# A change to a kernel

A Trainium2 kernel in raw Bass. Each change is traced through the code before it is run; then its result is given, and at the end why.

## The inputs

From the reference program:

~~~python
kernel_name = 'mk_sandwich_d1_jaxref_r4_5d108b'
~~~

The reference program's inputs, by name, type and shape:

~~~text
L0_attn_x: float32 [8, 2048, 256]
L0_attn_time_decay: float32 [256]
L0_attn_time_first: float32 [256]
L0_attn_time_mix_k: float32 [1, 1, 256]
L0_attn_time_mix_v: float32 [1, 1, 256]
L0_attn_time_mix_r: float32 [1, 1, 256]
L0_attn_Wk: float32 [256, 256]
L0_attn_Wv: float32 [256, 256]
L0_attn_Wr: float32 [256, 256]
L0_attn_Wo: float32 [256, 256]
L0_ffn_router_w: float32 [256, 8]
L0_ffn_w1: float32 [8, 256, 256]
L0_ffn_w2: float32 [8, 256, 256]
L0_ffn_shared_gate_up: float32 [256, 512]
L0_ffn_shared_down: float32 [256, 256]
L0_ffn_shared_gate_w: float32 [256, 1]
~~~

## The kernel

This version passes the check below. Parts that the changes do not touch are left out, as marked.

~~~python
from contextlib import ExitStack
import concourse.bass as bass
from concourse import mybir
ALU = mybir.AluOpType
ACT = mybir.ActivationFunctionType
AX_X = mybir.AxisListType.X
F32 = mybir.dt.float32
F32R = mybir.dt.float32r
BF16 = mybir.dt.bfloat16
U32 = mybir.dt.uint32
I32 = mybir.dt.int32
P = 128
TC = 512
NT = TC // P
EPS = 1e-5
EBOUND = 2.0 ** 57
CARRY = 4
BLK = 256
XW = 272
def rwkv_moe(nc, x, decay, u_in, mix_k, mix_v, mix_r, wkT, wvT, wrT, woT, router, w1, w2,
             gate_up, down, gate_w, out):
    B, T, D = x.shape
    E = w1.shape[0]
    H = D // P
    N = B * T
    NCH = N // TC
# ... lines 27 to 46 stand in the diff
        def sem(name):
            return ctx.enter_context(nc.semaphore(name))
        weh = sb("weh", [P, E * 1024], F32R)
        wel = sb("wel", [P, E * 1024], F32R)
        wqh = sb("wqh", [P, 3, 2, H, D], F32R)
        wql = sb("wql", [P, 3, 2, H, D], F32R)
        woh = sb("woh", [P, H, D], F32R)
        wol = sb("wol", [P, H, D], F32R)
        wgh = sb("wgh", [P, H, 2 * D], F32R)
        wgl = sb("wgl", [P, H, 2 * D], F32R)
# ... lines 57 to 62 left out
        h2h = sb("h2h", [P, H, TC], F32R)
        h2l = sb("h2l", [P, H, TC], F32R)
        rkh = sb("rkh", [P, H, TC], F32R)
        rkl = sb("rkl", [P, H, TC], F32R)
        shh = sb("shh", [P, H, TC], F32R)
        shl = sb("shl", [P, H, TC], F32R)
        xin = sb("xin", [P, NT, D])
        nx = sb("nx", [P, NT, D])
        kk = sb("kk", [P, H, TC])
        vv = sb("vv", [P, H, TC])
        tr = sb("tr", [P, H, TC])
        dl = sb("dl", [P, H, TC])
        al = sb("al", [P, H, TC])
        be = sb("be", [P, H, TC])
        ee = sb("ee", [P, H, TC + 1])
        st = sb("st", [P, 2, H, TC + 1])
        pc = sb("pc", [P, H])
        hf = sb("hf", [P, H, TC])
        x1 = sb("x1", [P, NT, D])
        h2n = sb("h2n", [P, NT, XW])
        ysh = sb("ysh", [P, NT, D])
        ident = sb("ident", [P, P])
# ... lines 85 to 93 left out
        mhalf = sb("mhalf", [P, NT])
        zero = sb("zero", [P, H])
        bst = sb("bst", [P, 3, NT, 6])
# ... lines 97 to 107 stand in the diff
        idx = sb("idx", [P, NT, 8], U32)
        idf = sb("idf", [P, NT, 8])
        ex = sb("ex", [P, NT, E])
# ... lines 111 to 119 stand in the diff
        posa = sb("posa", [P, 2 * NT])
# ... lines 121 to 143 stand in the diff
        pR = [PS[6], PS[4]]
# ... lines 145 to 153 left out
        def flat(t):
            return t[:, :, :].rearrange("p a t -> p (a t)")
# ... lines 156 to 159 left out
        s_const = sem("s_const")
# ... lines 161 to 171 left out
        s_bst = {n: sem(f"s_bst{n}") for n in (0, 3, 4)}
# ... lines 173 to 181 stand in the diff
        s_hl = sem("s_hl")
# ... lines 183 to 211 left out
        s_x1 = sem("s_x1")
        s_h2 = sem("s_h2")
# ... lines 214 to 217 left out
        s_ro = sem("s_ro")
        s_pl = sem("s_pl")
        s_wt = sem("s_wt")
# ... lines 221 to 227 left out
        s_shh = sem("s_shh")
# ... lines 229 to 251 stand in the diff
        s_hid = sem("s_hid")
# ... lines 253 to 255 left out
        s_ah = sem("s_ah")
# ... lines 257 to 308 stand in the diff
        bigj = [t[:, 0:E * NJ].rearrange("p (e b) -> p e b", e=E) for t in room]
        def h2n_of(m):
# ... lines 311 to 318 stand in the diff
        @block.sync
        def _(sp):
# ... lines 321 to 338 left out
            def tails():
                sp.wait_ge(s_zt, 2)
                for s in range(2):
                    sp.dma_start(d_xd[s][E * CAP:E * CAP + BLK, :].rearrange("(p j) d -> p j d", p=P), zt
# ... lines 343 to 348 stand in the diff
                    r = sp.value_load(tail[0:1, 0, e:e + 1], min_val=0, max_val=E * CAP - BLK)
                    sp.dma_start(d_xd[0][bass.ds(r, BLK), :].rearrange("(p j) d -> p j d", p=P), zt).then_inc(s_tail, 16)
                    ends.append(r)
                return ends
            def shared_tails(ends):
                for r in ends:
                    sp.dma_start(d_xs[bass.ds(r, BLK), :].rearrange("(p j) d -> p j d", p=P), zt[:, :, 0:D]).then_inc(s_tail3, 16)
# ... lines 356 to 367 stand in the diff
                if i % 2 == 0 and i // 2 < E:
                    raw = wel[:, i // 2 * 1024:(i // 2 + 1) * 1024].bitcast(F32)
# ... lines 370 to 373 left out
                                     ).then_inc(s_we, 16)
# ... lines 375 to 445 stand in the diff
            g.memset(ident[:, :], 0.0).then_inc(s_const, 1)
            g.memset(lowf[:, :], 1.0).then_inc(s_const, 1)
            pool.wait_ge(s_const, 2)
            g.affine_select(out=ident[:, :], in_=ident[:, :], compare_op=ALU.not_equal, fill=1.0,
                            base=0, pattern=[[-1, P]], channel_multiplier=1).then_inc(s_const, 1)
            g.affine_select(out=lowf[:, :], in_=lowf[:, :], compare_op=ALU.is_gt, fill=0.0,
                            base=0, pattern=[[1, P]], channel_multiplier=-1).then_inc(s_const, 1)
# ... lines 453 to 464 stand in the diff
            for e in range(E):
                last = g.memset(iotac[:, e:e + 1], float(e * CAP))
            last.then_inc(s_const, 1)
            for e in range(E):
                last = g.memset(tb[:, :, e:e + 1], float(e * CAP))
            last.then_inc(s_const, 1)
            pool.wait_ge(s_const, NCONST)
            def norm_scale(w, c, mvw, nm):
# ... lines 473 to 478 left out
                g.tensor_tensor(nb[:, w, :], nm, rstd[:, w, :], ALU.mult).then_inc(s_nb[w], 1)
            def scale_in(c):
                if c:
                    pool.wait_ge(s_nx, n(c - 1, NT, NT))
# ... lines 483 to 488 stand in the diff
                if m:
                    pool.wait_ge(s_x1, n(m - 1, NT, NT))
                g.tensor_scalar(var[:, 1, :], sq[:, 0, :], 1.0 / D, EPS, ALU.mult, ALU.add).then_inc(s_va[1], 1)
                pool.wait_ge(s_va[1], m + 1)
                g.tensor_tensor(rstd[:, 1, :], var[:, 1, :], mhalf[:, :], ALU.pow).then_inc(s_rs[1], 1)
            def scale_h2(m):
                pool.wait_ge(s_sqh, n(m, NT, NT))
                if m:
                    pool.wait_ge(s_h2, n(m - 1, NT, NT))
                g.tensor_scalar(var[:, 2, :], sq[:, 1, :], 1.0 / D, EPS, ALU.mult, ALU.add).then_inc(s_va[2], 1)
                pool.wait_ge(s_va[2], m + 1)
# ... lines 500 to 507 stand in the diff
                    k = s * NT + j
                    g.indirect_dma_start(d_xd[s], bass.IndirectOffsetOnAxis(ap=ixs[:, m % 2, k:k + 1], axis=0),
                                         h2n_of(m)[:, j, :], None).then_inc(s_sct, 16)
            def shared_scatter(m):
                pool.wait_ge(s_pl, n(m, NPL, L_IX))
                for j in range(NT):
                    pool.wait_ge(s_ys, n(m, NT, j + 1))
                    g.indirect_dma_start(d_xs, bass.IndirectOffsetOnAxis(ap=ixs[:, m % 2, j:j + 1], axis=0),
                                         ysh_of(m)[:, j, :], None).then_inc(s_scy, 16)
            scale_in(0)
            for i in range(NCH + 6):
# ... lines 519 to 526 stand in the diff
                    scale_h2(i - 4)
# ... lines 528 to 532 left out
                if 0 < i < NCH:
# ... lines 534 to 561 stand in the diff
            copy = A.copy
            def all_of(t):
                return t[:, :, :].rearrange("p a n -> p (a n)")
            A.preload_act_table_set("natural_log_exp_and_others")
# ... lines 566 to 661 left out
            def squares_h2(m):
# ... lines 663 to 666 left out
                for j in range(NT):
                    if n(m, NT, j) >= 2:
                        act.wait_ge(s_sqh, n(m, NT, j) - 1)
                    A.activation(sqo[:, 1, j % 2, :], x1[:, j, :], ACT.Square, bias=nmx[:, m % 4, j:j + 1],
                                 accum_out=sq[:, 1, j:j + 1]).then_inc(s_sqh, 1)
# ... lines 672 to 679 left out
            def r_tanh(i):
                if i:
                    act.wait_ge(s_q, i)
                for a in range(H):
                    act.wait_ge(s_pr, n(i, 2, a + 1))
                    A.activation(tr[:, a, :], pR[a][:, :], ACT.Tanh, scale=0.5).then_inc(s_tr, 1)
# ... lines 686 to 693 stand in the diff
            def gate_weight(m):
                act.wait_ge(s_ro, n(m, NRO, R_LG))
                if m:
                    act.wait_ge(s_wt, n(m - 1, NWT, W_SUM))
                A.activation(sgt[:, :], lg[:, :, E], ACT.Exp, scale=-1.0).then_inc(s_sg, 1)
# ... lines 699 to 705 stand in the diff
                A.activation(be[:, :, :], be[:, :, :], ACT.Ln).then_inc(s_ln, 1)
                act.wait_ge(s_ln, i + 1)
                A.activation(be[:, :, :], be[:, :, :], ACT.Exp, scale=-1.0).then_inc(s_r0, 1)
# ... lines 709 to 737 left out
            for i in range(NCH + 5):
# ... lines 739 to 789 left out
                    experts_high(EORDER[6:E])
# ... lines 791 to 801 stand in the diff
                    copy(xTh[t % 2], PS[t % 2][:, :]).then_inc(s_xh, 1)
# ... lines 803 to 809 stand in the diff
                    A.activation(sil[u % 3], hidB[u % 3][:, :], ACT.Silu).then_inc(s_sil, 1)
                    act.wait_ge(s_sil, u + 1)
# ... lines 812 to 826 stand in the diff
            temp = (al, be, ee)
            def mix(i):
                dve.wait_ge(s_wld[i // 2], 32)
                src = flat(stage[i // 2])[:, (i % 2) * H * D:(i % 2 + 1) * H * D]
# ... lines 831 to 964 left out
            def route(m):
# ... lines 966 to 973 left out
                V.tensor_reduce(lg[:, :, :], parts.rearrange("p j s e -> p j e s"), AX_X, ALU.add).then_inc(s_ro, 1)
                dve.wait_ge(s_ro, n(m, NRO, R_LG))
                for j in range(NT):
# ... lines 977 to 983 stand in the diff
                last.then_inc(s_ro, 1)
                dve.wait_ge(s_ro, n(m, NRO, R_IDX))
                V.tensor_copy(idf[:, :, :], idx[:, :, :]).then_inc(s_ro, 1)
                dve.wait_ge(s_ro, n(m, NRO, R_IDF))
                experts = iota8[:, :].unsqueeze(1).to_broadcast([P, NT, E])
# ... lines 989 to 1000 stand in the diff
                dve.wait_ge(s_pl, n(m, NPL, L_POS))
                V.tensor_tensor(tb[:, :, :], tb[:, :, :],
                                pRK[:, 2 * NT * E:2 * (NT + 1) * E].rearrange("p (s e) -> p s e", s=2), ALU.add
                                ).then_inc(s_pl, 1)
                V.tensor_tensor(pm[:, :, :, :], mm[:, :, :, :], pos[:, :, :, :], ALU.mult).then_inc(s_pl, 1)
                dve.wait_ge(s_pl, n(m, NPL, L_PM))
                V.tensor_reduce(posa[:, :], pm[:, :, :, :].rearrange("p s j e -> p (s j) e"), AX_X, ALU.add
                                ).then_inc(s_pl, 1)
                dve.wait_ge(s_pl, n(m, NPL, L_POSA))
                if m >= 2:
# ... lines 1011 to 1025 stand in the diff
                if m >= 2:
# ... lines 1027 to 1039 stand in the diff
                dve.wait_ge(s_tr, n(i, 2, 2))
                V.scalar_tensor_tensor(out=dl[:, :, :], in0=tr[:, :, :], scalar=1.0, in1=dl[:, :, :],
                                       op0=ALU.add, op1=ALU.mult).then_inc(s_q, 1)
# ... lines 1043 to 1086 left out
            centred(0, flat(dl)[:, 0:H * D].rearrange("p (a n) -> p a n", a=H))
            dve.wait_ge(s_const, NCONST)
# ... lines 1089 to 1095 stand in the diff
            low_part(all_of(wgl), flat(tr), all_of(wgh))
            dve.wait_ge(s_wh, 6)
            low_part(all_of(wdl), flat(dl)[:, 0:H * D], all_of(wdh))
# ... lines 1099 to 1166 left out
            def experts_of(h):
                V.tensor_reduce(tbf[:, 0, h, :], big[h], AX_X, ALU.add).then_inc(s_tb, 1)
                dve.wait_ge(s_tb, n(h, NTB, 7))
                V.tensor_tensor(big[h], big[h], wstep[:, h, :].unsqueeze(1).to_broadcast([P, NBP, E]), ALU.mult
                                ).then_inc(s_tb, 1)
# ... lines 1172 to 1218 stand in the diff
                if t == 7:
                    ends_of(1)
                if t == 9:
                    experts_of(1)
# ... lines 1223 to 1229 stand in the diff
                        dve.wait_ge(s_hid, t - 1)
# ... lines 1231 to 1255 stand in the diff
            def transposes(src, a, bank, done):
                for j in range(NT):
                    ins = nc.tensor.transpose(bank[a][:, j * P:(j + 1) * P], src[:, j, a * P:(a + 1) * P], ident[:, :])
# ... lines 1259 to 1271 left out
            def tokens_product(bank, half, hi, lo, wh, wl):
                for j in (2 * half, 2 * half + 1):
                    at = slice(j * P, (j + 1) * P)
# ... lines 1275 to 1340 left out
            for i in range(NCH + 5):
# ... lines 1342 to 1394 left out
                if on(i - 3):
                    free((i - 5, s_ys, NT, 4), (i - 4, s_hs, 2, 1), (i - 4, s_h2l, 2, 1))
                    T2(i - 3, 0)
# ... lines 1398 to 1412 stand in the diff
# ... lines 1413 to 1418 left out
                for f in range(2):
                    todo = []
                    for a in range(H):
                        at = slice(a * D, (a + 1) * D)
# ... lines 1423 to 1427 left out
            def block_out(w, e):
# ... lines 1429 to 1433 left out
                for j in range(2):
                    todo = []
                    for f in range(2):
                        at = slice(f * D + j * P, f * D + (j + 1) * P)
# ... lines 1438 to 1442 left out
            for t in range(NB + 3):
                if t < NB:
                    block_in(t)
                if 0 <= t - 1 < NB:
                    if t == 1:
# ... lines 1448 to 1454 stand in the diff
_VECTORS = ["L0_attn_time_decay", "L0_attn_time_first", "L0_attn_time_mix_k", "L0_attn_time_mix_v",
# ... lines 1456 to 1476 left out
~~~

## The check

Each version is built for the chip and then run in the instruction-level simulator with its race detector on. The run must end, and the outputs must be finite and agree with the reference within bounds. A version can fail by a data race, a semaphore race, a deadlock, NaN or inf, wrong values, a read of memory that it has not written, or a refusal by the build. The simulator fills memory that was never written with NaN and refuses most reads of bytes that still belong to an earlier tile.

## Change 1, to the kernel above

~~~diff
--- before.py
+++ after.py
@@ -27,20 +27,23 @@
     assert D == 256 and E == 8 and T == CARRY * TC
     RW = E + 2
     CAP = N + BLK
+    C_W, C_POS, C_TOK, C_EXT = D, D + 2, D + 3, D + 4
+    NEXT = XW - C_EXT
+    SKIP = 2.0
     NF = N // BLK
     NB1 = NF + E - 1
     NB = 2 * NB1
     NBP = NB1 + 1
+    NX = NYB = 12
+    LY = 5
+    NPR = 4
+    NPAIR = (NB1 + 1) // 2
     NJ = N // BLK
     x_v = x.rearrange("b (c j p) d -> (b c) p j d", j=NT, p=P)
-    d_x1 = nc.dram_tensor("d_x1", [N, D], F32).ap()
-    x1_a = d_x1.rearrange("(c j p) d -> c p j d", j=NT, p=P)
-    x1_c = d_x1.rearrange("(c p j) d -> c p (j d)", j=NT, p=P)
-    out_c = out.rearrange("b (c p j) d -> (b c) p (j d)", j=NT, p=P)
+    out_r = out.rearrange("b t d -> (b t) d")
     d_xd = [nc.dram_tensor(f"d_xd{s}", [E * CAP + BLK, XW], F32).ap() for s in range(2)]
     d_xs = nc.dram_tensor("d_xs", [E * CAP + BLK, D], F32).ap()
-    NSINK = E + NB1 - NF + 1
-    d_y = nc.dram_tensor("d_y", [N + 1 + NSINK * BLK, D], F32).ap()
+    d_ys = nc.dram_tensor("d_ys", [E * CAP + BLK, D], F32).ap()
     with ExitStack() as ctx:
         def sb(name, shape, dt=F32):
             return ctx.enter_context(nc.sbuf_tensor(name, shape, dt))
@@ -97,11 +100,11 @@
         mv = sb("mv", [P, 3, NT, 2])
         sq = sb("sq", [P, 2, NT])
         sqo = sb("sqo", [P, 2, 2, D], BF16)
-        var = sb("var", [P, 5, NT])
+        var = sb("var", [P, 3, NT])
         nmn = sb("nmn", [P, 2, NT])
         nmx = sb("nmx", [P, 4, NT])
-        rstd = sb("rstd", [P, 5, NT])
-        nb = sb("nb", [P, 5, NT])
+        rstd = sb("rstd", [P, 3, NT])
+        nb = sb("nb", [P, 3, NT])
         wom = sb("wom", [P, H])
         lg = sb("lg", [P, NT, RW])
         top = sb("top", [P, NT, 8])
@@ -111,9 +114,7 @@
         pw = sb("pw", [P, NT, E])
         ssum = sb("ssum", [P, 2, 2, NT])
         mm = sb("mm", [P, 2, NT, E], BF16)
-        m12 = sb("m12", [P, NT, E], BF16)
         pm = sb("pm", [P, 2, NT, E])
-        cwt = sb("cwt", [P, NT, E])
         pos = sb("pos", [P, 2, NT, E])
         tb = sb("tb", [P, 2, E])
         sgt = sb("sgt", [P, NT])
@@ -121,23 +122,22 @@
         ixs = sb("ixs", [P, 2, 2 * NT], U32)
         toki = sb("toki", [P, NT], I32)
         tok = sb("tok", [P, NT])
-        sinki = sb("sinki", [P, 2, E], I32)
-        tabo = sb("tabo", [P, 2, NBP])
-        cwb = sb("cwb", [P, 8, 2])
-        ixb = sb("ixb", [P, 8, 2], U32)
+        ext = sb("ext", [P, 2, NT, NEXT])
+        sqw = sb("sqw", [P, NPR, 4])
+        varw = sb("varw", [P, NPR, 4])
+        rsw = sb("rsw", [P, NPR, 4])
+        mh4 = sb("mh4", [P, 4])
         cnt = sb("cnt", [P, 2, E])
         nbk = sb("nbk", [P, 2, E])
         cum = sb("cum", [P, 2, E])
         wstep = sb("wstep", [P, 2, E])
         ones8 = sb("ones8", [P, E])
         tabx = sb("tabx", [P, 2, NBP], I32)
-        tabe = sb("tabe", [P, 2, NBP], I32)
         tabp = sb("tabp", [P, 2, NBP], I32)
         tail = sb("tail", [P, 2, E], I32)
         ioti = sb("ioti", [P, NBP], I32)
         iotb = sb("iotb", [P, NBP])
         iot2 = sb("iot2", [P, NBP])
-        iot3 = sb("iot3", [P, NBP])
         PS = [ctx.enter_context(nc.psum_tensor(f"PS{i}", [P, TC], F32)) for i in range(8)]
         pK = [PS[1], PS[0]]
         pV = [PS[1], PS[0]]
@@ -173,9 +173,11 @@
         s_mv = {n: sem(f"s_mv{n}") for n in (0, 3, 4)}
         s_sqo = sem("s_sqo")
         s_sqh = sem("s_sqh")
-        s_va = [sem(f"s_va{n}") for n in range(5)]
-        s_rs = [sem(f"s_rs{n}") for n in range(5)]
-        s_nb = [sem(f"s_nb{n}") for n in range(5)]
+        s_va = [sem(f"s_va{n}") for n in range(3)]
+        s_rs = [sem(f"s_rs{n}") for n in range(3)]
+        s_nb = [sem(f"s_nb{n}") for n in range(3)]
+        s_ex = sem("s_ex")
+        s_exc = sem("s_exc")
         s_nx = sem("s_nx")
         s_T1 = sem("s_T1")
         s_hh = sem("s_hh")
@@ -229,23 +231,19 @@
         s_shl = sem("s_shl")
         s_dn = sem("s_dn")
         s_ys = sem("s_ys")
-        s_st1 = sem("s_st1")
         s_scy = sem("s_scy")
-        s_hz = sem("s_hz")
-        s_sink = sem("s_sink")
         s_sct = sem("s_sct")
         s_zt = sem("s_zt")
         s_tb = sem("s_tb")
         s_tb0 = sem("s_tb0")
-        s_tok = sem("s_tok")
         s_tab = sem("s_tab")
         s_tail = sem("s_tail")
         s_tail2 = sem("s_tail2")
         s_tail3 = sem("s_tail3")
-        s_xb = [sem(f"s_xb{i}") for i in range(4)]
-        s_tl = sem("s_tl")
-        s_yo = [sem(f"s_yo{i}") for i in range(6)]
-        s_yl = [sem(f"s_yl{i}") for i in range(6)]
+        s_tail4 = sem("s_tail4")
+        s_xb = [sem(f"s_xb{i}") for i in range(NX)]
+        s_yo = [sem(f"s_yo{i}") for i in range(NYB)]
+        s_yl = [sem(f"s_yl{i}") for i in range(NYB)]
         s_Tx = sem("s_Tx")
         s_xh = sem("s_xh")
         s_xl = sem("s_xl")
@@ -257,52 +255,43 @@
         s_al2 = sem("s_al2")
         s_yp = sem("s_yp")
         s_y = sem("s_y")
-        s_cx = [sem(f"s_cx{i}") for i in range(4)]
         s_cen = sem("s_cen")
-        s_res = sem("s_res")
-        s_out = [sem(f"s_out{i}") for i in range(5)]
-        R_LG, R_TOP, R_EX, R_IDX, R_IDF, R_MM, R_M12 = range(1, 8)
-        NRO = 7
-        L_POS, L_TB, L_PM, L_POSA, L_IX, L_DST = range(1, 7)
-        NPL = 6
-        W_SUM, W_CWT, W_SG, W_CW = range(2, 6)
-        NWT = 5
-        NCONST = 15
+        s_sqw = sem("s_sqw")
+        s_vaw = sem("s_vaw")
+        s_rsw = sem("s_rsw")
+        s_back = sem("s_back")
+        s_fin = sem("s_fin")
+        R_LG, R_TOP, R_EX, R_IDX, R_IDF, R_MM = range(1, 7)
+        NRO = 6
+        L_POS, L_TB, L_PM, L_POSA, L_IX, L_P2, L_DST = range(1, 8)
+        NPL = 7
+        W_SUM, W_SG, W_CW = range(2, 5)
+        NWT = 4
+        NCONST = 16
         NCN = 4
         def n(c, per, k):
             return c * per + k
         def rows(t):
             return flat(t).rearrange("p (j d) -> p j d", j=NT)
-        xb = [flat(t)[:, 0:2 * XW].rearrange("p (j d) -> p j d", j=2) for t in (kk, vv, tr, dl)]
+        old = [t[:, :, :, :, :].rearrange("p q s a n -> p (q s a n)").bitcast(F32) for t in (wqh, wql)]
+        old += [flat(t).bitcast(F32) for t in (wgh, wgl)]
+        xb = [old[i // 5][:, i % 5 * 2 * XW:(i % 5 + 1) * 2 * XW] for i in range(10)] + [t[:, 0:2 * XW] for t in old[2:4]]
+        xb = [t.rearrange("p (j d) -> p j d", j=2) for t in xb]
         sil = [flat(t)[:, i * 2 * D:(i + 1) * 2 * D] for t, i in ((al, 0), (be, 0), (al, 1))]
         hidB, outB = PS[2:5], PS[5:8]
         zt = ee[:, :, :].rearrange("p a t -> p (a t)")[:, 0:2 * XW].rearrange("p (j d) -> p j d", j=2)
-        yb = [t[:, i:i + 2, :] for i in (0, 2) for t in (xin, nx, x1)]
-        NYB = len(yb)
-        NYL = [(NB1 - i + NYB - 1) // NYB for i in range(NYB)]
-        assert NYB == 6
+        yb = [flat(t)[:, i * 2 * D:(i + 1) * 2 * D].rearrange("p (j d) -> p j d", j=2)
+              for i in range(2) for t in (kk, vv, tr, dl, nx, x1)]
+        assert len(xb) == NX and len(yb) == NYB
+        xk = [flat(t)[:, i * 2 * D:(i + 1) * 2 * D].rearrange("p (j d) -> p j d", j=2) for t in (ysh, xin) for i in range(2)]
         xTh = [hTh[:, 0, 0:TC], rkh[:, 0, :]]
         xTl = [hTl[:, 0, 0:TC], rkl[:, 0, :]]
         aTh = [h2h[:, 0, :], shh[:, 0, :], h2h[:, 1, :]]
         aTl = [h2l[:, 0, :], shl[:, 0, :], h2l[:, 1, :]]
         w1h = [shh[:, 1, :], rkh[:, 1, :]]
         w1l = [shl[:, 1, :], rkl[:, 1, :]]
-        old = [wqh[:, i, :, :, :] for i in range(3)] + [wql[:, i, :, :, :] for i in range(3)]
-        old = [t.rearrange("p s a n -> p (s a n)").bitcast(F32) for t in old]
-        old += [flat(t).bitcast(F32) for t in (wgh, wgl, h2h, h2l, rkh, rkl, shh, shl)]
-        NS, NY, AHEAD = 14, 6, 4
-        NXG = 6
-        stC = st[:, :, :, :].rearrange("p k a t -> p (k a t)")
-        xC = old[0:8] + [stC[:, i * NT * D:(i + 1) * NT * D] for i in range(2)]
-        xC += [ee[:, :, :].rearrange("p a t -> p (a t)")[:, 0:NT * D], flat(hf), flat(ysh), flat(h2n)[:, 0:NT * D]]
-        xC += [t[:, i * NT * D:(i + 1) * NT * D].bitcast(F32) for t in (weh, wel) for i in range(E)] + old[12:14]
-        assert len(xC) == NCH and NS + 3 * NXG == NCH
-        yC = [flat(t) for t in (tr, dl, al, be)] + old[8:10]
-        oC = [flat(t) for t in (xin, nx, x1, kk, vv)]
-        NO = len(oC)
         tbf = flat(hf)[:, 0:4 * NBP].rearrange("p (k s b) -> p k s b", k=2, s=2)
         stf = st[:, :, :, :].rearrange("p k a t -> p (k a t)")
-        y_v = d_y[1:N + 1, :].rearrange("(c p j) d -> c p (j d)", j=NT, p=P)
         h2x = stf[:, 0:NT * XW].rearrange("p (j d) -> p j d", j=NT)
         room = (flat(al), flat(h2n))
         big = [t[:, 0:E * NBP].rearrange("p (b e) -> p b e", e=E) for t in room]
@@ -311,8 +300,8 @@
             return h2x if m == NCH - 1 else h2n[:, :, :]
         def ysh_of(m):
             return xin[:, :, :] if m == NCH - 1 else ysh[:, :, :]
-        def rest_of(c):
-            return 0 if c < NS else 1 + (c - NS) // NXG
+        def landed(w):
+            return s_yo[w % NYB], 32 * (w // NYB + 1)
         def on(c):
             return 0 <= c < NCH
         block = ctx.enter_context(nc.Block())
@@ -343,6 +332,8 @@
                                  ).then_inc(s_tail, 16)
                 sp.dma_start(d_xs[E * CAP:E * CAP + BLK, :].rearrange("(p j) d -> p j d", p=P), zt[:, :, 0:D]
                              ).then_inc(s_tail3, 16)
+                sp.dma_start(d_ys[E * CAP:E * CAP + BLK, :].rearrange("(p j) d -> p j d", p=P), zt[:, :, 0:D]
+                             ).then_inc(s_tail4, 16)
                 sp.wait_ge(s_tab, 1)
                 ends = []
                 for e in range(E):
@@ -356,12 +347,7 @@
             def tail_2(e):
                 r = sp.value_load(tail[0:1, 1, e:e + 1], min_val=0, max_val=E * CAP - BLK)
                 sp.dma_start(d_xd[1][bass.ds(r, BLK), :].rearrange("(p j) d -> p j d", p=P), zt).then_inc(s_tail2, 16)
-            sp.wait_ge(s_hz, 1)
-            for k in range(0, NSINK, 2):
-                w = min(2, NSINK - k)
-                at = N + 1 + k * BLK
-                sp.dma_start(d_y[at:at + w * BLK, :].rearrange("(p j) d -> p j d", p=P),
-                             flat(hf)[:, 0:2 * w * D].rearrange("p (j d) -> p j d", d=D)).then_inc(s_sink, 16)
+                sp.dma_start(d_ys[bass.ds(r, BLK), :].rearrange("(p j) d -> p j d", p=P), zt[:, :, 0:D]).then_inc(s_tail4, 16)
             sp.wait_ge(s_wl, NP)
             sp.dma_start(x1[:, :, :], x_v[0]).then_inc(s_xr, 16)
             for i in range(NCH + 4):
@@ -375,71 +361,49 @@
                 if 0 < i < NCH:
                     sp.wait_ge(s_nx, n(i - 1, NT, NT))
                     sp.dma_start(xin[:, :, :], x_v[i]).then_inc(s_x, 16)
-                if on(i - 4):
-                    sp.wait_ge(s_x1, n(i - 4, NT, NT))
-                    sp.dma_start(x1_a[i - 4], x1[:, :, :]).then_inc(s_st1, 16)
                 if 0 < i - 3 < NCH:
-                    sp.wait_ge(s_st1, 16 * (i - 3))
                     sp.wait_ge(s_h2, n(i - 3 - 1, NT, NT))
                     sp.dma_start(x1[:, :, :], x_v[i - 3]).then_inc(s_xr, 16)
             ends = tails()
-            sp.wait_ge(s_tab, 5)
+            sp.wait_ge(s_tab, 3)
             sp.wait_ge(s_sct, 16 * 2 * NT * NCH)
             sp.wait_ge(s_tail, 16 * (E + 2))
-            sp.wait_ge(s_sink, 16 * ((NSINK + 1) // 2))
-            sp.wait_ge(s_st1, 16 * NCH)
             first_row = {}
             def load_block(b):
-                if b >= 4:
-                    sp.wait_ge(s_Tx, b - 3)
-                    sp.wait_ge(s_tl, 2 * (b - 3))
+                if b >= NX:
+                    sp.wait_ge(*landed(b - NX))
                 s = b // NB1
                 r = sp.value_load(tabx[0:1, s, b % NB1:b % NB1 + 1], min_val=0, max_val=E * CAP)
-                first_row[b % 3] = r
-                sp.dma_start(xb[b % 4], d_xd[s][bass.ds(r, BLK), :].rearrange("(p j) d -> p j d", p=P)
-                             ).then_inc(s_xb[b % 4], 16)
-            def load_shared(b):
-                if b >= NYB:
-                    sp.wait_ge(s_yo[b % NYB], 32 * (b // NYB))
-                sp.dma_start(yb[b % NYB], d_xs[bass.ds(first_row[b % 3], BLK), :].rearrange("(p j) d -> p j d", p=P)
-                             ).then_inc(s_yl[b % NYB], 16)
-            def load_rest(c):
-                sp.dma_start(xC[c], x1_c[c]).then_inc(s_cx[rest_of(c)], 16)
-            for b in range(NB):
+                first_row[b % (LY + 1)] = r
+                sp.dma_start(xb[b % NX], d_xd[s][bass.ds(r, BLK), :].rearrange("(p j) d -> p j d", p=P)
+                             ).then_inc(s_xb[b % NX], 16)
+            def load_result(w):
+                if w >= NYB:
+                    sp.wait_ge(*landed(w - NYB))
+                rows_in = d_xs if w < NB1 else d_ys
+                sp.dma_start(yb[w % NYB], rows_in[bass.ds(first_row[w % (LY + 1)], BLK), :].rearrange("(p j) d -> p j d", p=P)
+                             ).then_inc(s_yl[w % NYB], 16)
+            for b in range(NB + LY):
                 if b == NB1:
-                    sp.wait_ge(s_tab, 9)
+                    sp.wait_ge(s_tab, 5)
                     sp.wait_ge(s_tail2, 16 * E)
-                load_block(b)
+                if b < NB:
+                    load_block(b)
                 if b == 1:
                     shared_tails(ends)
                 if 3 <= b < 3 + E:
                     tail_2(b - 3)
-                if b == 3 + E + 7:
-                    sp.wait_ge(s_tail2, 16 * E)
-                    sp.wait_ge(s_tab, 9)
-                if 0 <= b - 2 < NB1:
-                    if b == 2:
+                if b >= LY:
+                    if b == LY:
                         sp.wait_ge(s_scy, 16 * NT * NCH)
                         sp.wait_ge(s_tail3, 16 * (E + 1))
-                    load_shared(b - 2)
-                if b >= 8 and b % 3 == 0 and b // 3 - 3 < NS:
-                    load_rest(b // 3 - 3)
-            sp.wait_ge(s_yp, NB)
-            for c in range(NS, NCH):
-                load_rest(c)
-            for i in range(NYB):
-                sp.wait_ge(s_yo[i], 32 * ((NB - i + NYB - 1) // NYB))
-            for c in range(NCH + AHEAD):
-                if c < NCH:
-                    if c >= NY:
-                        sp.wait_ge(s_res, n(c - NY, NT, NT))
-                    sp.dma_start(yC[c % NY], y_v[c]).then_inc(s_yl[c % NY], 16)
-                if c >= AHEAD:
-                    m = c - AHEAD
-                    sp.wait_ge(s_res, n(m, NT, NT))
-                    sp.dma_start(out_c[m], oC[m % NO]).then_inc(s_out[m % NO], 16)
-            for i in range(NO):
-                sp.wait_ge(s_out[i], 16 * ((NCH - i + NO - 1) // NO))
+                    if b - LY == NB1:
+                        sp.wait_ge(s_tail4, 16 * (E + 1))
+                        for w in range(NB1 - NYB, NB1):
+                            sp.wait_ge(*landed(w))
+                    load_result(b - LY)
+            for w in range(NB - NYB, NB):
+                sp.wait_ge(*landed(w))
         @block.gpsimd
         def _(pool):
             g = nc.gpsimd
@@ -453,12 +417,12 @@
             g.memset(rwf[:, :, :], 0.0).then_inc(s_const, 1)
             g.memset(mhalf[:, :], -0.5).then_inc(s_const, 1)
             g.memset(zero[:, :], 0.0).then_inc(s_const, 1)
-            g.memset(hf[:, :, :], 0.0).then_inc(s_hz, 1)
+            g.memset(mh4[:, :], -0.5).then_inc(s_const, 1)
+            g.memset(ext[:, :, :, :], 0.0).then_inc(s_const, 1)
             g.memset(oneb[:, :], 1.0).then_inc(s_const, 1)
             g.memset(ones8[:, :], 1.0).then_inc(s_const, 1)
             g.iota(ioti[:, :], [[1, NBP]], base=0, channel_multiplier=0).then_inc(s_const, 1)
-            g.iota(toki[:, :], [[P, NT]], base=1, channel_multiplier=1).then_inc(s_const, 1)
-            g.iota(sinki[:, :, :], [[1, 2], [BLK, E]], base=N + 1, channel_multiplier=2).then_inc(s_const, 1)
+            g.iota(toki[:, :], [[P, NT]], base=0, channel_multiplier=1).then_inc(s_const, 1)
             for e in range(E):
                 last = g.memset(iota8[:, e:e + 1], float(e))
             last.then_inc(s_const, 1)
@@ -483,6 +447,7 @@
                 if c >= 4:
                     pool.wait_ge(s_sqh, n(c - 4, NT, NT))
                     pool.wait_ge(s_nb[2], c - 3)
+                    pool.wait_ge(s_ex, n(c - 4, 2, 2))
                 norm_scale(0, c, mv[:, 0, :, :], nmx[:, c % 4, :])
             def scale_o(m):
                 pool.wait_ge(s_sqo, n(m, NT, NT))
@@ -500,8 +465,16 @@
                 g.tensor_tensor(rstd[:, 2, :], var[:, 2, :], mhalf[:, :], ALU.pow).then_inc(s_rs[2], 1)
                 pool.wait_ge(s_rs[2], m + 1)
                 g.tensor_tensor(nb[:, 2, :], nmx[:, m % 4, :], rstd[:, 2, :], ALU.mult).then_inc(s_nb[2], 1)
+                if m >= 2:
+                    pool.wait_ge(s_exc, m - 1)
+                g.tensor_tensor(ext[:, m % 2, :, 0], var[:, 2, :], rstd[:, 2, :], ALU.mult).then_inc(s_ex, 1)
+                g.tensor_copy(ext[:, m % 2, :, 1], nmx[:, m % 4, :]).then_inc(s_ex, 1)
             def scatter(m, s):
-                pool.wait_ge(s_h2, n(m, NT, NT))
+                if s == 0:
+                    pool.wait_ge(s_h2, n(m, NT, NT))
+                    pool.wait_ge(s_ex, n(m, 2, 2))
+                    g.tensor_copy(h2n_of(m)[:, :, C_EXT:XW], ext[:, m % 2, :, :]).then_inc(s_exc, 1)
+                    pool.wait_ge(s_exc, m + 1)
                 pool.wait_ge(s_pl, n(m, NPL, L_DST))
                 pool.wait_ge(s_wt, n(m, NWT, W_CW))
                 for j in range(NT):
@@ -519,8 +492,9 @@
                 if i == NCH + 3:
                     pool.wait_ge(s_rkh, NCH)
                     pool.wait_ge(s_rkl, NCH)
-                    g.memset(zt[:, :, 0:D + E], 0.0).then_inc(s_zt, 1)
-                    g.tensor_copy(zt[:, :, D + E:XW], sinki[:, :, :]).then_inc(s_zt, 1)
+                    g.memset(zt, 0.0).then_inc(s_zt, 1)
+                    pool.wait_ge(s_zt, 1)
+                    g.memset(zt[:, :, C_POS:C_TOK + 1], SKIP).then_inc(s_zt, 1)
                 if on(i - 4):
                     scale_o(i - 4)
                 if i - 4 == NCH - 1:
@@ -534,28 +508,36 @@
                     scale_in(i)
                 if on(i - 6):
                     shared_scatter(i - 6)
-            for w in range(NB):
-                pool.wait_ge(s_tl, 2 * (w + 1))
+            def rows_at(w, j, col):
+                return bass.IndirectOffsetOnAxis(ap=xb[w % NX][:, j, col:col + 1].bitcast(U32), axis=0)
+            def sums_out(w):
                 pool.wait_ge(s_y, 2 * (w + 1))
-                if w < NB1:
-                    for j in range(2):
-                        g.indirect_dma_start(d_y, bass.IndirectOffsetOnAxis(ap=ixb[:, w % 8, j:j + 1], axis=0),
-                                             yb[w % NYB][:, j, :], None).then_inc(s_yo[w % NYB], 16)
-                else:
-                    if w == NB1:
-                        for i in range(NYB):
-                            pool.wait_ge(s_yo[i], 32 * ((NB1 - i + NYB - 1) // NYB))
-                    for j in range(2):
-                        g.indirect_dma_start(d_y, bass.IndirectOffsetOnAxis(ap=ixb[:, w % 8, j:j + 1], axis=0),
-                                             yb[w % NYB][:, j, :], None, compute_op=ALU.add).then_inc(s_yo[w % NYB], 16)
-            for c in range(NCH):
-                w = 3 + c % 2
-                pool.wait_ge(s_sqo, n(NCH + c, NT, NT))
-                if c >= 2:
-                    pool.wait_ge(s_res, n(c - 2, NT, NT))
-                g.tensor_scalar(var[:, w, :], sq[:, c % 2, :], 1.0 / D, EPS, ALU.mult, ALU.add).then_inc(s_va[w], 1)
-                pool.wait_ge(s_va[w], c // 2 + 1)
-                g.tensor_tensor(rstd[:, w, :], var[:, w, :], mhalf[:, :], ALU.pow).then_inc(s_rs[w], 1)
+                for j in range(2):
+                    g.indirect_dma_start(d_ys, rows_at(w, j, C_POS), yb[w % NYB][:, j, :], None,
+                                         bounds_check=E * CAP - 1, oob_is_err=False).then_inc(s_yo[w % NYB], 16)
+            def last_scale(q):
+                many = min(2, NB1 - 2 * q)
+                at = slice(0, 2 * many)
+                pool.wait_ge(s_sqw, 2 * (2 * q + many))
+                if q >= NPR:
+                    pool.wait_ge(s_fin, 4 * (q - NPR + 1))
+                g.tensor_scalar(varw[:, q % NPR, at], sqw[:, q % NPR, at], 1.0 / D, EPS, ALU.mult, ALU.add).then_inc(s_vaw, 1)
+                pool.wait_ge(s_vaw, q + 1)
+                g.tensor_tensor(rsw[:, q % NPR, at], varw[:, q % NPR, at], mh4[:, at], ALU.pow).then_inc(s_rsw, 1)
+            def tokens_out(v):
+                w = NB1 + v
+                pool.wait_ge(s_fin, 2 * (v + 1))
+                for j in range(2):
+                    g.indirect_dma_start(out_r, rows_at(w, j, C_TOK), yb[w % NYB][:, j, :], None,
+                                         bounds_check=N - 1, oob_is_err=False).then_inc(s_yo[w % NYB], 16)
+            for w in range(NB1):
+                sums_out(w)
+            for q in range(NPAIR + 1):
+                if q < NPAIR:
+                    last_scale(q)
+                for v in (2 * q - 2, 2 * q - 1):
+                    if 0 <= v < NB1:
+                        tokens_out(v)
         @block.scalar
         def _(act):
             A = nc.scalar
@@ -686,8 +668,6 @@
             def gate(m):
                 if m:
                     act.wait_ge(s_shl, n(m - 1, 2, 2))
-                else:
-                    act.wait_ge(s_sink, 16 * ((NSINK + 1) // 2))
                 for f in range(H):
                     act.wait_ge(s_gt, n(m, 2, f + 1))
                     A.activation(hf[:, f, :], pG[f][:, :], ACT.Silu).then_inc(s_hs, 1)
@@ -699,7 +679,7 @@
             def routed_exps(m):
                 act.wait_ge(s_ro, n(m, NRO, R_EX))
                 if m:
-                    act.wait_ge(s_wt, n(m - 1, NWT, W_CWT))
+                    act.wait_ge(s_wt, n(m - 1, NWT, W_CW))
                 A.activation(pw[:, :, :], ex[:, :, :], ACT.Exp).then_inc(s_pw, 1)
             def reciprocal(i):
                 act.wait_ge(s_den, i + 1)
@@ -791,11 +771,21 @@
                 if on(i - 5):
                     shared_out(i - 5)
             A.preload_act_table(ACT.Silu)
-            act.wait_ge(s_tab, 5)
-            for t in range(NB + 1):
+            act.wait_ge(s_tab, 3)
+            def last_squares(v):
+                w, q, k = NB1 + v, v // 2, v % 2
+                if q >= NPR:
+                    act.wait_ge(s_vaw, q - NPR + 1)
+                act.wait_ge(s_y, 2 * (w + 1))
+                for j in range(2):
+                    if 2 * v + j >= 2:
+                        act.wait_ge(s_sqw, 2 * v + j - 1)
+                    A.activation(sqo[:, 0, j, :], yb[w % NYB][:, j, :], ACT.Square,
+                                 accum_out=sqw[:, q % NPR, 2 * k + j:2 * k + j + 1]).then_inc(s_sqw, 1)
+            for t in range(NB + 4):
                 if t < NB:
                     if t == NB1:
-                        act.wait_ge(s_tab, 9)
+                        act.wait_ge(s_tab, 5)
                     act.wait_ge(s_Tx, t + 1)
                     if t >= 2:
                         act.wait_ge(s_hid, t - 1)
@@ -803,7 +793,7 @@
                     base = act.value_load(tabp[0:1, t // NB1, t % NB1:t % NB1 + 1], min_val=0, max_val=(E - 1) * 1024)
                     copy(w1h[t % 2], weh[:, bass.ds(base, H * D)]).then_inc(s_w1h, 1)
                 u = t - 1
-                if u >= 0:
+                if 0 <= u < NB:
                     act.wait_ge(s_hid, u + 1)
                     if u >= 3:
                         act.wait_ge(s_al2, u - 2)
@@ -812,15 +802,8 @@
                     if u >= 3:
                         act.wait_ge(s_yp, u - 2)
                     copy(aTh[u % 3], sil[u % 3]).then_inc(s_ah, 1)
-            for c in range(NCH):
-                act.wait_ge(s_yl[c % NY], 16 * (NYL[c % NY] + c // NY + 1))
-                if c >= 2:
-                    act.wait_ge(s_va[3 + c % 2], c // 2)
-                for j in range(NT):
-                    at = slice(j * D, (j + 1) * D)
-                    act.wait_ge(s_sqo, n(NCH + c, NT, j) - 1)
-                    A.activation(sqo[:, 0, j % 2, :], yC[c % NY][:, at], ACT.Square, accum_out=sq[:, c % 2, j:j + 1]
-                                 ).then_inc(s_sqo, 1)
+                if t - 4 >= NB1:
+                    last_squares(t - 4 - NB1)
         @block.vector
         def _(dve):
             V = nc.vector
@@ -977,7 +960,7 @@
                     last = V.max(top[:, j, :], lg[:, j, 0:E])
                 last.then_inc(s_ro, 1)
                 dve.wait_ge(s_ro, n(m, NRO, R_TOP))
-                V.tensor_tensor(ex[:, :, :], lg[:, :, 0:E], top[:, :, 0:1].to_broadcast([P, NT, E]), ALU.subtract
+                V.tensor_tensor(ex[:, :, :], top[:, :, :], top[:, :, 0:1].to_broadcast([P, NT, E]), ALU.subtract
                                 ).then_inc(s_ro, 1)
                 for j in range(NT):
                     last = V.max_index(idx[:, j, :], top[:, j, :], lg[:, j, 0:E])
@@ -989,12 +972,7 @@
                 V.tensor_tensor(mm[:, 0, :, :], experts, idf[:, :, 0:1].to_broadcast([P, NT, E]), ALU.is_equal)
                 V.tensor_tensor(mm[:, 1, :, :], experts, idf[:, :, 1:2].to_broadcast([P, NT, E]), ALU.is_equal
                                 ).then_inc(s_ro, 1)
-                dve.wait_ge(s_ro, n(m, NRO, R_MM))
-                V.tensor_tensor(m12[:, :, :], mm[:, 0, :, :], mm[:, 1, :, :], ALU.add).then_inc(s_ro, 1)
             def place(m):
-                if m:
-                    dve.wait_ge(s_pl, n(m - 1, NPL, L_DST))
-                    V.tensor_scalar(tok[:, :], tok[:, :], float(TC), None, ALU.add).then_inc(s_tok, 1)
                 dve.wait_ge(s_rk, m + 1)
                 V.tensor_tensor(pos[:, :, :, :], pRK[:, 0:2 * NT * E].rearrange("p (s j e) -> p s j e", s=2, j=NT),
                                 tb[:, :, :].unsqueeze(2).to_broadcast([P, 2, NT, E]), ALU.add).then_inc(s_pl, 1)
@@ -1011,15 +989,13 @@
                     dve.wait_ge(s_sct, 16 * 2 * NT * (m - 1))
                     dve.wait_ge(s_scy, 16 * NT * (m - 1))
                 V.tensor_copy(ixs[:, m % 2, :], posa[:, :]).then_inc(s_pl, 1)
-                if m:
-                    dve.wait_ge(s_tok, m)
                 if 0 < m < NCH - 1:
                     dve.wait_ge(s_sct, 16 * 2 * NT * m)
                 elif m:
                     dve.wait_ge(s_num, NCH)
                     dve.wait_ge(s_den, NCH)
-                V.tensor_tensor(h2n_of(m)[:, :, D + E:XW], m12[:, :, :], tok[:, :].unsqueeze(2).to_broadcast([P, NT, E]), ALU.mult
-                                ).then_inc(s_pl, 1)
+                V.tensor_copy(h2n_of(m)[:, :, C_POS].bitcast(U32), posa[:, NT:2 * NT]).then_inc(s_pl, 1)
+                V.tensor_scalar(h2n_of(m)[:, :, C_TOK].bitcast(U32), tok[:, :], float(m * TC), None, ALU.add).then_inc(s_pl, 1)
             def weights(m):
                 dve.wait_ge(s_pw, m + 1)
                 dve.wait_ge(s_sg, m + 1)
@@ -1027,13 +1003,12 @@
                     dve.wait_ge(s_ys, n(m - 2, NT, NT))
                 V.tensor_reduce(ssum[:, m % 2, 0, :], pw[:, :, :], AX_X, ALU.add).then_inc(s_wt, 1)
                 V.tensor_scalar(ssum[:, m % 2, 1, :], sgt[:, :], 1.0, None, ALU.add).then_inc(s_wt, 1)
-                V.tensor_tensor(cwt[:, :, :], m12[:, :, :], pw[:, :, :], ALU.mult).then_inc(s_wt, 1)
                 dve.wait_ge(s_wt, n(m, NWT, W_SUM))
                 V.reciprocal(ssum[:, m % 2, :, :], ssum[:, m % 2, :, :]).then_inc(s_wt, 1)
                 dve.wait_ge(s_wt, n(m, NWT, W_SG))
                 if 0 < m < NCH - 1:
                     dve.wait_ge(s_sct, 16 * 2 * NT * m)
-                V.tensor_tensor(h2n_of(m)[:, :, D:D + E], cwt[:, :, :], ssum[:, m % 2, 0, :].unsqueeze(2).to_broadcast([P, NT, E]),
+                V.tensor_tensor(h2n_of(m)[:, :, C_W:C_W + 2], pw[:, :, 0:2], ssum[:, m % 2, 0, :].unsqueeze(2).to_broadcast([P, NT, 2]),
                                 ALU.mult).then_inc(s_wt, 1)
             def gated(i):
                 dve.wait_ge(s_num, i + 1)
@@ -1089,7 +1064,6 @@
             V.tensor_copy(iotb[:, :], ioti[:, :]).then_inc(s_prep, 1)
             V.tensor_copy(tok[:, :], toki[:, :]).then_inc(s_prep, 1)
             V.tensor_scalar(iot2[:, :], ioti[:, :], float(BLK), None, ALU.mult).then_inc(s_tb0, 1)
-            V.tensor_scalar(iot3[:, :], ioti[:, :], float(BLK), -(NF - 1.0) * BLK, ALU.mult, ALU.add).then_inc(s_tb0, 1)
             dve.wait_ge(s_wh, 4)
             low_part(all_of(wol), x1[:, 0:2, :].rearrange("p j d -> p (j d)"), all_of(woh))
             dve.wait_ge(s_wh, 5)
@@ -1172,47 +1146,44 @@
                 dve.wait_ge(s_tb, n(h, NTB, 8))
             def starts_of(h):
                 V.tensor_reduce(tbf[:, 1, h, :], big[h], AX_X, ALU.add).then_inc(s_tb, 1)
-                V.scalar_tensor_tensor(out=tabo[:, h, :], in0=tbf[:, 0, h, :], scalar=E - 0.5, in1=iot3[:, :],
-                                       op0=ALU.is_ge, op1=ALU.mult).then_inc(s_tab, 1)
                 dve.wait_ge(s_tb, n(h, NTB, 9))
                 V.tensor_tensor(tbf[:, 1, h, :], tbf[:, 1, h, :], iot2[:, :], ALU.add).then_inc(s_tb, 1)
-                V.tensor_scalar(tabe[:, h, :], tbf[:, 0, h, :], float(E - 1), None, ALU.min).then_inc(s_tab, 1)
                 V.tensor_scalar(tabp[:, h, :], tbf[:, 0, h, :], float(E - 1), 1024.0, ALU.min, ALU.mult).then_inc(s_tab, 1)
                 dve.wait_ge(s_tb, n(h, NTB, 10))
                 V.tensor_scalar(tabx[:, h, :], tbf[:, 1, h, :], float(E * CAP), None, ALU.min).then_inc(s_tab, 1)
             NTB = 9
             dve.wait_ge(s_shl, n(NCH - 1, 2, 2))
             dve.wait_ge(s_tb, 1)
-            dve.wait_ge(s_tb0, 2)
+            dve.wait_ge(s_tb0, 1)
             blocks_of(0)
             ends_of(0)
             experts_of(0)
             starts_of(0)
-            dve.wait_ge(s_tab, 5)
-            dve.wait_ge(s_st1, 16 * NCH)
-            def ends(t):
-                e = dve.value_load(tabe[0:1, t // NB1, t % NB1:t % NB1 + 1], min_val=0, max_val=E - 1)
-                if t >= 8:
-                    dve.wait_ge(s_yo[(t - 8) % NYB], 32 * ((t - 8) // NYB + 1))
-                V.tensor_copy(cwb[:, t % 8, :], xb[t % 4][:, :, bass.ds(e + D, 1)].rearrange("p j o -> p (j o)")
-                              ).then_inc(s_tl, 1)
-                V.tensor_scalar(ixb[:, t % 8, :], xb[t % 4][:, :, bass.ds(e + (D + E), 1)].rearrange("p j o -> p (j o)"),
-                                tabo[:, t // NB1, t % NB1:t % NB1 + 1], None, ALU.add).then_inc(s_tl, 1)
+            dve.wait_ge(s_tab, 3)
             def y_out(w):
                 dve.wait_ge(s_yp, w + 1)
-                if w < NB1:
-                    dve.wait_ge(s_yl[w % NYB], 16 * (w // NYB + 1))
-                else:
-                    dve.wait_ge(s_yo[w % NYB], 32 * (w // NYB))
+                dve.wait_ge(s_yl[w % NYB], 16 * (w // NYB + 1))
+                col = C_W + w // NB1
                 for j in range(2):
                     t = yb[w % NYB][:, j, :]
-                    part = outB[w % 3][:, j * D:(j + 1) * D]
-                    if w < NB1:
-                        V.scalar_tensor_tensor(out=t, in0=part, scalar=cwb[:, w % 8, j:j + 1], in1=t, op0=ALU.mult,
-                                               op1=ALU.add).then_inc(s_y, 1)
-                    else:
-                        V.tensor_scalar(t, part, cwb[:, w % 8, j:j + 1], None, ALU.mult).then_inc(s_y, 1)
-            for t in range(NB + 3):
+                    V.scalar_tensor_tensor(out=t, in0=outB[w % 3][:, j * D:(j + 1) * D], scalar=xb[w % NX][:, j, col:col + 1],
+                                           in1=t, op0=ALU.mult, op1=ALU.add).then_inc(s_y, 1)
+            def back(v):
+                w = NB1 + v
+                if v >= 4:
+                    dve.wait_ge(s_fin, 2 * (v - 3))
+                for j in range(2):
+                    V.tensor_scalar(xk[v % 4][:, j, :], xb[w % NX][:, j, 0:D], xb[w % NX][:, j, C_EXT:C_EXT + 1], xb[w % NX][:, j, C_EXT + 1:C_EXT + 2],
+                                    ALU.mult, ALU.subtract).then_inc(s_back, 1)
+            def final(v):
+                w, q, k = NB1 + v, v // 2, v % 2
+                dve.wait_ge(s_rsw, q + 1)
+                dve.wait_ge(s_back, 2 * (v + 1))
+                for j in range(2):
+                    t = yb[w % NYB][:, j, :]
+                    V.scalar_tensor_tensor(out=t, in0=t, scalar=rsw[:, q % NPR, 2 * k + j:2 * k + j + 1],
+                                           in1=xk[v % 4][:, j, :], op0=ALU.mult, op1=ALU.add).then_inc(s_fin, 1)
+            for t in range(NB + 6):
                 if t == 5:
                     dve.wait_ge(s_sct, 16 * 2 * NT * NCH)
                     blocks_of(1)
@@ -1223,7 +1194,7 @@
                 if t == 11:
                     starts_of(1)
                 if t == NB1:
-                    dve.wait_ge(s_tab, 9)
+                    dve.wait_ge(s_tab, 5)
                 if t < NB:
                     dve.wait_ge(s_xh, t + 1)
                     if t >= 2:
@@ -1231,25 +1202,18 @@
                     V.tensor_tensor(xTl[t % 2], PS[t % 2][:, :], xTh[t % 2].bitcast(F32), ALU.subtract).then_inc(s_xl, 1)
                     base = dve.value_load(tabp[0:1, t // NB1, t % NB1:t % NB1 + 1], min_val=0, max_val=(E - 1) * 1024)
                     V.tensor_copy(w1l[t % 2], wel[:, bass.ds(base, H * D)]).then_inc(s_w1l, 1)
-                    ends(t)
                 u = t - 1
                 if 0 <= u < NB:
                     dve.wait_ge(s_ah, u + 1)
                     if u >= 3:
                         dve.wait_ge(s_yp, u - 2)
                     V.tensor_tensor(aTl[u % 3], sil[u % 3], aTh[u % 3].bitcast(F32), ALU.subtract).then_inc(s_al2, 1)
-                if t >= 3:
+                if 0 <= t - 3 < NB:
                     y_out(t - 3)
-            for c in range(NCH):
-                w = 3 + c % 2
-                dve.wait_ge(s_cx[rest_of(c)], 16 * (NXG if c >= NS else NS))
-                if c >= NO:
-                    dve.wait_ge(s_out[c % NO], 16 * (c // NO))
-                dve.wait_ge(s_rs[w], c // 2 + 1)
-                for j in range(NT):
-                    at = slice(j * D, (j + 1) * D)
-                    V.scalar_tensor_tensor(out=oC[c % NO][:, at], in0=yC[c % NY][:, at], scalar=rstd[:, w, j:j + 1],
-                                           in1=xC[c][:, at], op0=ALU.mult, op1=ALU.add).then_inc(s_res, 1)
+                if 0 <= t - 3 - NB1 < NB1:
+                    back(t - 3 - NB1)
+                if t - 6 >= NB1:
+                    final(t - 6 - NB1)
         @block.tensor
         def _(pe):
             mm_ = nc.tensor.matmul
@@ -1398,15 +1362,15 @@
                     free((i - 1, s_tr, 2, 2), (i - 4, s_pl, NPL, L_TB), (i - 4, s_h2l, 2, 2))
                     T2(i - 3, 1)
             pe.wait_ge(s_wl, NP + E)
-            pe.wait_ge(s_tab, 5)
+            pe.wait_ge(s_tab, 3)
             def block_in(t):
-                pe.wait_ge(s_xb[t % 4], 16 * (t // 4 + 1))
+                pe.wait_ge(s_xb[t % NX], 16 * (t // NX + 1))
                 if t >= 2:
                     pe.wait_ge(s_xl, t - 1)
                 for a in range(H):
                     for j in range(2):
                         ins = nc.tensor.transpose(PS[t % 2][:, a * D + j * P:a * D + (j + 1) * P],
-                                                  xb[t % 4][:, j, a * P:(a + 1) * P], ident[:, :])
+                                                  xb[t % NX][:, j, a * P:(a + 1) * P], ident[:, :])
                 ins.then_inc(s_Tx, 1)
             def block_hidden(u):
                 pe.wait_ge(s_w1h, u + 1)
@@ -1448,7 +1412,7 @@
                         pe.wait_ge(s_ys, n(NCH - 1, NT, NT))
                     block_hidden(t - 1)
                 if t - 3 == NB1:
-                    pe.wait_ge(s_tab, 9)
+                    pe.wait_ge(s_tab, 5)
                 if t >= 3:
                     e = pe.value_load(tabp[0:1, (t - 3) // NB1, (t - 3) % NB1:(t - 3) % NB1 + 1], min_val=0, max_val=(E - 1) * 1024)
                     block_out(t - 3, e)
~~~

### Trace

1. Hunks in order.
- Shapes: adds C_W=256, C_POS=258, C_TOK=259, C_EXT=260, NEXT=12, NX=NYB=12, LY=5; d_x1 and d_y go, d_ys arrives.
- SBUF tensors: drops m12, cwt, tabo, tabe, iot3, cwb, ixb and sinki; adds ext, sqw, varw, rsw, mh4.
- Semaphores: 12 each of s_xb, s_yo, s_yl; s_ex, s_exc, s_tail4, s_sqw, s_vaw, s_rsw, s_back, s_fin added; the s_st1, s_sink, s_tl, s_cx, s_res, s_out group removed; constants renumbered.
- Aliases: xb moves into wqh/wql/wgh/wgl, yb into kk, vv, tr, dl, nx, x1, xk into ysh/xin.
- Sync: d_ys tails, new load loop. Gpsimd: ext, SKIP, sums_out, last_scale, tokens_out. Scalar: last_squares. Vector: route, place, weights, y_out, back, final. Tensor: modulus NX, s_tab 3/5.

2. Sizes. The old assert `NS + 3 * NXG == NCH` gives NCH = 32, so N = 16384, NF = 64, NB1 = 71, NB = 142, NPAIR = 36. wqh holds 3·2·2·256 = 3072 words; five slots of 544 need 2720. wgh holds 1024. Each yb source is 1024 words, two slots of 512. The SBUF tensor list shrinks: ext costs 384 bytes, while tabo and tabe alone return 1152. Semaphores rise by about seven net; the full total is not printed.

3. Constant counts. NCONST: sinki leaves, mh4 and ext come, 15 → 16. s_tb0 now has only iot2, and the wait is 1. s_tab: one for tail plus tabp and tabx gives 3, then 5; the old 5 and 9 fit the same split with four tables. NRO = 6, NPL = 7 (POS, TB, PM, POSA, IX, P2, DST) and NWT = 4 (sum, +1, reciprocal, CW) each match their increments.

4. Is xb free when block 0 loads? Sync waits `s_tab, 3` and all s_sct. Vector passes `dve.wait_ge(s_shl, n(NCH - 1, 2, 2))` before it makes the tables, so the gate/up products that read wgh/wgl are finished; the last scatter implies the last projections through wqh/wql. yb is first filled at b = 5, after `s_scy` reached its total. xk in ysh/xin is written by back only after y_out(71) waited s_yl, which follows that wait. Closed.

5. Row meaning. Routing now exponentiates sorted `top - top0`; the sum over eight is unchanged and `pw[:, :, 0:2]` are the two chosen weights, read through `col = C_W + w // NB1`. C_POS is the second choice's row as U32, so sums_out puts first result plus shared row into d_ys exactly where d_xd[1] holds that token. C_TOK is tok + m·512 from base 0. The ext columns hold var·rstd, which is the standard deviation, and nmx = −mean; back computes h·std − nmx = x. The algebra holds. All 272 columns are written: 0–255, 256–257, 258, 259, 260–271.

6. Padding rows. Could an unwritten or wrong row be reached? zt is zero with 2.0 in columns 258–259; read as U32 that is 0x40000000, above both bounds, so the scatter skips it with oob_is_err False. The partial block's end in d_ys is zeroed by tail_2 at the second choice's counts, and spare blocks read E·CAP, zeroed in tails(). s_tail4 gets 1 + 8 increments and is waited at 16·9 before any d_ys load. Tail rows are disjoint from scattered rows, since CAP = N + BLK leaves 256 rows past any count.

7. Does ext have ordering gaps? scale_h2(m) waits `s_exc, m - 1` from m = 2, freeing the slot used by scatter(m−2). scale_in(c) reuses nmx[c%4] only after s_ex reaches 2(c−3). scatter(m, 0) copies ext after s_h2 and s_ex, then waits s_exc before its DMA. The line that issues scatter is left out; if scatter(i−5) is issued in iteration i, s_exc(m−2) precedes scale_h2(m) at i = m+4. The writer of h2n behind s_h2 is also left out, but it must itself respect the previous scatter since it overwrites columns 0–255.

8. act's pw wait moves to W_CW, the last read of pw. weights(m−1) reaches it after `s_sct` for chunks below m−1, which depends on earlier scatters and not on pw of chunk m. No cycle there.

9. Block loop, first trips: load_block(0..4), then b = 5 loads block 5 and result 0. first_row has six places; b−5 and b differ modulo 6. b = 12 waits landed(0) = s_yo[0] ≥ 32, met by sums_out(0), which needs y_out(0) only. Slot reuse at b also covers Tensor and Vector reads, because the scatter follows s_y, and for later blocks s_fin.

10. Middle trip: b = 76 waits all of w = 59..70 landed before load_result(71). Blocks to 76 and results to 70 are already loaded, and y_out(70) needs t = 73. At b = 83 the wait is landed(71), that is tokens_out(0). Pool runs last_scale(1) first, needing squares of v = 3 (w = 74), issued by act at t = 78. Block 78 and result 77 were queued by b = 82, so no cycle forms. In general the need is w + 7 against a blocked load at w + 12.

11. Vector against act and pool: final(0) at t = 77 needs s_rsw 1, hence squares of v = 1 at act t = 76, hence y_out(72) at t = 75. final(2) at t = 79 needs act t = 78, y_out(74) at t = 77. For q = 4, last_scale waits s_fin 4 and last_squares waits s_vaw 1, both long past.

12. Last trips: v = 70 is alone in q = 35: many = 1, columns 0–1, s_sqw 142. act runs to t = 145, giving v = 70; Vector runs to t = 147, final(70). tokens_out covers 69 (none for 71) and 68, 70; sync waits the last twelve slots.

13. Races on yb and DRAM. Squares read yb before s_sqw → s_rsw → final's in-place write; xk reuse waits `2 * (v - 3)`. s_yo, s_yl and s_xb have one transfer generation per slot in flight, which the Trainium skill asks for, and the two scatters of one slot are waited at the full 32. d_ys loads follow all landed sums. x1's reload loses s_st1, but the store is gone and s_h2 covers its readers. gate(0) loses s_sink together with the hf memset.

14. Operands: back's two pointer scalars are both F32; Vector's PSUM input is single; the index views are four-byte. GpSimd touches only SBUF. No fault has been found. The riskiest new access is the reuse of xb, which still supplies weights, ext and scatter indices late; `sp.wait_ge(*landed(b - NX))` closes it. Residual doubt lies in the left-out scatter placement and the semaphore total. The forecast is a pass.

Verdict before the run: it passes the check (chance of passing: 80 in 100).

### Result

The version passed the check. It also gave the right result on a Trainium2 chip.

## Why change 1 passed

A near version failed with a data race:

~~~text
RaceCondition: Single-core race (core 0)
WRITE(ysh) without proper synchronization with prior op READ(ysh) which is DVE instruction #2480, but this WRITE is only synchronized with DVE instructions through #2474.
Prior Instruction I-21081 : DVE TensorScalarPtr wait:S[s_back]>=2 out=[dt.float32@x1_set+512:[[1024, 128], [1, 256]]] in=[dt.float32@x1_set+512:[[1024, 128], [1, 256]], dt.float32@rsw_set:[[16, 128], [1, 1]], dt.float32@ysh_set:[[1024, 128], [1, 256]]] op0=AluOpType.mult reverse0=False op1=AluOpType.add reverse1=False apply_transpose=False is_tensor_scalar_addr=False is_scalar_tensor_tensor=True is_tensor_tensor_scan=False negate_second_output=False  update:S[s_fin]++1
[cut]
~~~

From that version to this one:

~~~diff
--- before.py
+++ after.py
@@ -1171,4 +1171,6 @@
             def back(v):
                 w = NB1 + v
+                if v >= 4:
+                    dve.wait_ge(s_fin, 2 * (v - 3))
                 for j in range(2):
                     V.tensor_scalar(xk[v % 4][:, j, :], xb[w % NX][:, j, 0:D], xb[w % NX][:, j, C_EXT:C_EXT + 1], xb[w % NX][:, j, C_EXT + 1:C_EXT + 2],
~~~

The place most easily broken is the four-slot ring `xk[v % 4]`, carved from `ysh` and `xin`. `back(v)` writes a slot that `final(v - 4)` read as `in1`. Both run on the Vector engine, but program order alone does not satisfy the checker.

The line that keeps it right is `dve.wait_ge(s_fin, 2 * (v - 3))` under `if v >= 4:`. `final` increments `s_fin` twice per block, so the value 2(v−3) means blocks 0 to v−4 are finished. At v = 4 the wait is for 2.

The near version lacks exactly those two lines. Its message shows a write to `ysh` against an earlier read of `ysh` by a DVE instruction with `wait:S[s_back]>=2`, `in1` in `ysh`, and `update:S[s_fin]++1`. That wait value fits `final(0)`, and its output at `x1_set+512` fits the first row (j = 0) of `yb[11]`, which is the second half of `x1`, w = 71. The writer is not printed; likely it is `back(4)`, which writes `xk[0]` again. The write was "only synchronized" through instruction #2474, while the reader is #2480.

The rule, that a same-engine reuse on the Vector engine needs synchronization (here a semaphore wait), comes from the message here. The Vector engine page states a measured hazard only for same-engine read-after-write, not for this write-after-read.

The trace in hindsight. The forecast was right. Step 13 decided it: it names the xk reuse wait `2 * (v - 3)`, though step 14 ranks xb reuse as riskier.

Loose rather than false: step 13, "waited at the full 32", which holds as the count that one use of a slot adds. `landed` waits for `32 * (w // NYB + 1)`, so 32 only for a slot's first use, then 64 and up. Step 9, "landed(0) = s_yo[0] ≥ 32, met by sums_out(0)", is right.

Recounted and holding: NB1 = 71, NB = 142, NPAIR = 36; 16 constants; `s_tab` 3 and 5; `s_sqw` 142; `s_tail4` 16·9.

Steps 7 and 14 rested on left-out lines, the call that issues `scatter` and the writer behind `s_h2`; step 2 left the semaphore total open. The pass settles these for the build and the simulator; the chip gave the right result.

To carry over. When a change adds a small ring of buffers that one engine both writes and later reads, check that the write reusing a slot comes after a wait that covers the last read of that slot, or after an explicit drain, even on the same engine.
